# A change to a kernel

A Trainium2 kernel in raw Bass. Each change is traced through the code before it is run; then its result is given, and at the end why.

## The inputs

The reference program's inputs, by name, type and shape:

~~~text
L0_attn_x: float32 [4, 256, 256]
L0_attn_q_kernel: float32 [16, 256, 128]
L0_attn_kv_kernel: float32 [2, 8, 256, 128]
L0_attn_out_kernel: float32 [16, 128, 256]
L0_attn_q_norm_scale: float32 [128]
L0_attn_k_norm_scale: float32 [128]
L0_ffn_w_gate: float32 [256, 1024]
L0_ffn_w_up: float32 [256, 1024]
L0_ffn_w_down: float32 [1024, 256]
L1_attn_W_K: float32 [16, 128, 256]
L1_attn_W_Q: float32 [16, 128, 256]
L1_attn_W_V: float32 [16, 128, 256]
L1_attn_W_O: float32 [256, 2048]
L1_ffn_W1: float32 [1024, 256]
L1_ffn_W2: float32 [256, 1024]
L1_ffn_W3: float32 [1024, 256]
~~~

## The kernel

This version passes the check below. Parts that the changes do not touch are left out, as marked.

~~~python
from contextlib import ExitStack
import concourse.bass as bass
from concourse import mybir
F32 = mybir.dt.float32
F32R = mybir.dt.float32r
# ... lines 6 to 12 stand in the diff
TOK = 1024
TILES = TOK // P
DH = 128
PAIRS = 8
UNITS = 8 * PAIRS
HID = 1024
# ... lines 19 to 24 left out
WA = (1024, 1536)
WA_FFN = 2048
WB = 512
WB_FFN = 1024
FIRST_SLOT, LOOP_FROM, LOOP_STEP, LOOPS, LAST_SLOT = -5, 11, 16, 3, 70
FIRST_TAIL = UNITS - 8 + 7
# ... lines 31 to 36 stand in the diff
    return it is not None or 0 <= c < UNITS
def need(eng, sem, it, c, per=1):
    if it is not None:
        eng.wait_ge(sem, it * (LOOP_STEP * per) + max(c, 1))
    elif c > 0:
        eng.wait_ge(sem, c)
def need_pairs(eng, sem, it, c, per_pair):
    if it is not None:
        eng.wait_ge(sem, it * (2 * per_pair) + c)
    elif c > 0:
        eng.wait_ge(sem, c)
def in_parts(L, it, m):
    return it is not None or FIRST_SPLIT[L] <= m < SPLIT_VALUES
def build(nc, x_in, wa, wax, wb, wdown0, w2t, consts, scales, out):
    with ExitStack() as ctx:
        def sb(name, shape, dt=F32):
            return ctx.enter_context(nc.sbuf_tensor(name, shape, dt))
        def sem(name):
            return ctx.enter_context(nc.semaphore(name))
        bank = [ctx.enter_context(nc.psum_tensor(f"bank{i}", [P, 512], F32)) for i in range(8)]
        S_BANK, PJ_BANK, TQ_BANK, PT_BANK, O_BANK, OP_BANK = 0, 2, 4, 5, 6, 7
        x = sb("x", [P, TILES, D])
# ... lines 59 to 69 stand in the diff
        probs_t = sb("probs_t", [P, 2, 384])
        negmax = sb("negmax", [P, 2, 2])
        rowsum = sb("rowsum", [P, 16, 2])
        rinv = sb("rinv", [P, 16, 2])
        sumsq = sb("sumsq", [P, 2, 3])
        meansq = sb("meansq", [P, 2, 3])
        rms_r = sb("rms_r", [P, TILES, 3])
        cst = sb("cst", [P, 1536])
        scl = sb("scl", [P, 4, DH])
        ident = cst[:, 0:128]
        mask = [cst[:, 768:1152], cst[:, 1152:1536]]
        cos_c = cst[:, 256:512].rearrange("p (i d) -> p i d", i=2)
        sin_c = cst[:, 512:768].rearrange("p (i d) -> p i d", i=2)
        had = cst[:, 128:256]
        zero = sb("zero", [P, 1])
        neg_half = sb("neg_half", [P, TILES])
        ln_stats = sb("ln_stats", [P, 4, 6])
# ... lines 87 to 98 stand in the diff
        turned0 = sb("turned0", [P, 2, 2, 256], F32R)
        sb("rest_of_work", [P, 1536])
        flags = work[:, 0:1024].bitcast(U8).rearrange("p (n t) -> p n t", t=512)
        sums = work[:, 1024:1536].bitcast(U8).rearrange("p (n t) -> p n t", t=512)
        votes = work[:, 1536:2048].bitcast(U8).rearrange("p (n t) -> p n t", t=512)
        flags2, sums2, votes2 = (a.bitcast(U16) for a in (flags, sums, votes))
        encf = [e[:, :, :].rearrange("p h t -> p (h t)").rearrange("p (j t) -> p j t", j=4) for e in enc]
        w2_a = sb("w2_a", [P, 8, D])
        with ExitStack() as first_layer:
            def sb0(name, shape):
                return first_layer.enter_context(nc.sbuf_tensor(name, shape, F32))
            rot_a = sb0("rot_a", [P, 2, 384])
            rot_b = sb0("rot_b", [P, 2, 384])
            cos_t = sb0("cos_t", [P, 2, 3, DH])
            sin_t = sb0("sin_t", [P, 2, 3, DH])
        v_early = sb("v_early", [P, 2, 2, 512], F32R)
        turned = [turned0, sb("turned1", [P, 2, 2, 256], F32R)]
        def v_part(L, part, slot, e):
            if L == 0:
                return b_w[slot][part][:, WB + e * DH:WB + (e + 1) * DH]
            if e < 2:
                return v_early[:, slot, part, e * D:(e + 1) * D]
            return b_w[slot][part][:, WB + (e - 2) * D:WB + (e - 1) * D]
        w2_b = work[:, 0:8 * D].rearrange("p (a d) -> p a d", d=D)
        s_x = [sem(f"x_loaded{i}") for i in range(4)]
        s_ident, s_rope, s_mask = sem("identity_loaded"), sem("rotation_loaded"), sem("masks_loaded")
        s_scl, s_w2 = sem("scales_loaded"), sem("w2_loaded")
        s_zero, s_half, s_scq = (sem(n) for n in ("zero_set", "half_set", "qscale_made"))
# ... lines 127 to 134 stand in the diff
        fnames = ("whi", "w", "gate", "up", "silu", "h", "abs", "cmp", "hs", "hi", "lo", "whi2", "w2", "down", "xadd")
        ff = [{n: sem(f"F{f}_{n}") for n in fnames} for f in range(2)]
        s_late, s_late_hi, s_late_lo = (sem("late_columns_" + n) for n in ("loaded", "high", "low"))
        s_bf, s_hadmm, s_hadev = (sem(n) for n in ("butterfly", "had_product", "w2_made"))
        s_out = sem("stored")
        def ffn_pieces(f):
# ... lines 141 to 143 left out
            ps = first + late[1] if f == 0 else late[0] + late[1] + first
            if f == 1:
                ps += [(f"b{s}", s, c, c) for s in range(2) for c in (0, 512)]
            return ps
        pieces = [ffn_pieces(f) for f in range(2)]
        POOL_PIECES = 2
        def pieces_until(f, last):
            return max(i + 1 for i, p in enumerate(pieces[f]) if p[0] == last)
        def need_pieces(eng, f, last):
            n = pieces_until(f, last)
# ... lines 154 to 157 left out
        def ln_dve_bn(dve, st, t):
            nc.vector.bn_stats(ln_stats[:, t % 4, :], x[:, t, :]).then_inc(ln["stats"], 1)
        def ln_dve_aggr(dve, st, t):
            dve.wait_ge(ln["stats"], 8 * st + t + 1)
            nc.vector.bn_aggr(ln_mv[:, t, :], ln_stats[:, t % 4, :]).then_inc(ln["mv"], 1)
        def ln_dve_ve(dve, st, t):
            dve.wait_ge(ln["mv"], 8 * st + t + 1)
            nc.vector.tensor_scalar(ln_ve[:, t:t + 1], ln_mv[:, t, 1:2], LN_EPS, None, ALU.add).then_inc(ln["ve"], 1)
# ... lines 166 to 169 left out
        def ln_dve_stats_two(dve, st, t):
# ... lines 171 to 174 left out
            nc.vector.tensor_scalar(ln_ve[:, t:t + 2].unsqueeze(2), ln_mv[:, t:t + 2, 1:2], LN_EPS, None,
                                    ALU.add).then_inc(ln["ve"], 2)
        def ln_pool_two(pool, st, t):
            pool.wait_ge(ln["ve"], 8 * st + t + 2)
            nc.gpsimd.tensor_tensor(ln_r[:, t:t + 2], ln_ve[:, t:t + 2], neg_half[:, 0:2], ALU.pow).then_inc(ln["r"], 2)
        def ln_pool(pool, st, t):
            i = 8 * st + t
            pool.wait_ge(ln["ve"], i + 1)
            nc.gpsimd.tensor_tensor(ln_r[:, t:t + 1], ln_ve[:, t:t + 1], neg_half[:, 0:1], ALU.pow).then_inc(ln["r"], 1)
        def ln_dve_scale(dve, st, t):
            i = 8 * st + t
            dve.wait_ge(ln["r"], i + 1)
            if i >= 4:
                dve.wait_ge(ln["turned"], i - 3)
            nc.vector.tensor_scalar(xn[:, t % 4, :], x[:, t, :], ln_mv[:, t, 0:1], ln_r[:, t:t + 1],
                                    ALU.subtract, ALU.mult).then_inc(ln["xn"], 1)
        def ln_pe(pe, st, t, bk):
            i = 8 * st + t
            pe.wait_ge(ln["xn"], i + 1)
            for c in range(NC):
                mm = pe.transpose(bank[bk][:, c * P:(c + 1) * P], xn[:, t % 4, c * P:(c + 1) * P], ident)
            mm.then_inc(ln["turned"], 1)
        def ln_act(act, st, t, bk):
            i = 8 * st + t
            act.wait_ge(ln["turned"], i + 1)
            src = bank[bk][:, 0:D].rearrange("p (c t) -> p c t", c=NC)
            nc.scalar.copy(xT[0][:, :, t * P:(t + 1) * P], src).then_inc(ln["hi"], 1)
        def ln_dve_lo(dve, st, t, bk):
            i = 8 * st + t
            dve.wait_ge(ln["hi"], i + 1)
            src = bank[bk][:, 0:D].rearrange("p (c t) -> p c t", c=NC)
            nc.vector.tensor_tensor(xT[1][:, :, t * P:(t + 1) * P], src, xT[0][:, :, t * P:(t + 1) * P].bitcast(F32),
                                    ALU.subtract).then_inc(ln["lo"], 1)
        def output_bank(m):
# ... lines 209 to 214 stand in the diff
                u = c % 8
                b, hh = u // 2, u % 2
                need(pe, s["max"], it, 2 * c - 2, 2)
                if L == 0:
                    need(pe, s["tqev"], it, c - hh + 2)
# ... lines 220 to 226 stand in the diff
                pe.matmul(ps[:, 128:384], qk[:, q, t0 + 128:t0 + 256], qk[:, k, t0:t0 + 256],
                          start=True, stop=True).then_inc(s["scores"], 1)
        def pe_output(pe, L, it, c):
            s = at[L]
            m = c - 6
            if live(it, m):
                t, slot = m % 8, (m // 8) % 2
                need(pe, s["elo"], it, m - t % 2 + 2)
                if t == 0:
# ... lines 236 to 241 stand in the diff
                    pe.wait_ge(s["tqev" if L == 0 else "vev"], UNITS)
                    if L == 1:
                        pe.wait_ge(s["vlo"], UNITS // 2)
                elif m > SECOND_OUTPUT_FROM:
                    pe.wait_ge(s["opadd"], m - 1)
                else:
                    need(pe, s["opadd"], it, m)
                for h in range(2):
                    for i, (l, r) in enumerate(PASSES):
                        mm = pe.matmul(output_bank(m)[:, h * D:(h + 1) * D], enc[l][:, h, t * P:(t + 1) * P],
                                       b_w[slot][r][:, h * D:(h + 1) * D], start=i == 0, stop=i == 2)
                mm.then_inc(s["op"], 1)
        def pe_turn_probs(pe, L, it, c):
            s = at[L]
            m = c - 2
            if live(it, m):
                need(pe, s["exp"], it, 2 * m + 2, 2)
                need(pe, s["ptev"], it, m)
                if it is not None or m > FIRST_SPLIT[L]:
                    need(pe, s["ptlo"], it, (m if it is not None else min(m, SPLIT_VALUES)) - FIRST_SPLIT[L])
                for j in range(3):
                    mm = pe.transpose(bank[PT_BANK][:, j * P:(j + 1) * P], probs[:, m % 4, j * P:(j + 1) * P], ident)
                mm.then_inc(s["pt"], 1)
        def pe_values(pe, L, it, c):
            s = at[L]
            m = c - 3
            if live(it, m):
                u = m % 8
                b, hh = u // 2, u % 2
                vc = 0 if L == 0 else hh * DH
                need(pe, s["ptev"], it, m + 1)
                need(pe, s["vev"], it, m - hh + 2)
                need(pe, s["elo"], it, m)
                if in_parts(L, it, m):
                    need(pe, s["ptlo"], it, m + 1 - FIRST_SPLIT[L])
                    need_pairs(pe, s["vlo"], it, (m - hh + 2 - FIRST_SPLIT[L]) // 2, 4)
                    for i, (l, r) in enumerate(PASSES):
# ... lines 279 to 287 stand in the diff
            if L == 0:
                m = c + 3
                if live(it, m):
                    need(pe, s["roped"], it, m + 1)
                    need(pe, s["tqev"], it, m)
                    for j in range(3):
                        mm = pe.transpose(bank[TQ_BANK][:, j * P:(j + 1) * P], rot_a[:, m % 2, j * P:(j + 1) * P], ident)
                    mm.then_inc(s["tq"], 1)
        def pe_slot(pe, L, it, c):
# ... lines 297 to 303 left out
                return
            if not (L == 1 and it is None and c < 2):
                pe_scores(pe, L, it, c)
            m = c + 5
            if live(it, m):
# ... lines 309 to 318 stand in the diff
                if L == 0:
# ... lines 320 to 331 stand in the diff
                mm.then_inc(s["proj"], 1)
            pe_output(pe, L, it, c)
            if L == 1:
                m = c + 5
                if live(it, m):
                    t, slot = m % 8, (m // 8) % 2
                    if it is None and m < 8:
                        pe.wait_ge(ln["lo"], 16 + 4 * (m // 4 + 1))
                    need(pe, s["vev"], it, m)
                    need_pairs(pe, s["vlo"], it, (m + 1) // 2, 4)
                    for i, (g, (l, r)) in enumerate([(g, p) for g in range(NC) for p in PASSES]):
                        mm = pe.matmul(bank[TQ_BANK][:, 0:D], xT[l][:, g, t * P:(t + 1) * P],
                                       a_w[slot][r][:, g * 768 + 512:(g + 1) * 768], start=i == 0, stop=i == 5)
                    mm.then_inc(s["vproj"], 1)
# ... lines 346 to 350 left out
        def act_turned(act, L, it, m):
            s = at[L]
            if live(it, m):
                need(act, s["pt"], it, m + 1)
                need(act, s["pv"], it, m - 1)
                if in_parts(L, it, m):
                    nc.scalar.copy(turned[L][:, 0, m % 2, :], bank[PT_BANK][:, 0:256])
                    nc.scalar.copy(probs_t[:, m % 2, 256:384], bank[PT_BANK][:, 256:384]).then_inc(s["ptev"], 1)
                else:
                    nc.scalar.copy(probs_t[:, m % 2, :], bank[PT_BANK][:, 0:384]).then_inc(s["ptev"], 1)
        def act_slot(act, L, it, c):
# ... lines 362 to 365 left out
            if live(it, m):
                u = m % 8
                b, hh = u // 2, u % 2
                need(act, s["pv"], it, m + 1)
                need(act, s["op"], it, m - hh - 6)
                nc.scalar.copy(enc[0][:, hh, b * D:(b + 1) * D], bank[O_BANK][:, 0:D]).then_inc(s["ehi"], 1)
            m = c + 4
            if live(it, m):
# ... lines 374 to 381 stand in the diff
                    nc.scalar.copy(v[:, m // 8 % 2, t, 0:DH], bank[PJ_BANK + m % 2][:, 384:512]).then_inc(s["vev"], 1)
# ... lines 383 to 391 stand in the diff
                    need(act, s["vproj"], it, m + 1)
                    need(act, s["pv"], it, m - t % 2 - 14)
                    if it is None and m == 0:
# ... lines 395 to 403 stand in the diff
                    t = m % 8
                    need(act, s["tq"], it, m + 1)
                    need(act, s["scores"], it, m - t % 2 - 6)
                    nc.scalar.copy(qk[:, 0:3, t * P:(t + 1) * P],
                                   bank[TQ_BANK][:, 0:384].rearrange("p (a t) -> p a t", a=3)).then_inc(s["tqev"], 1)
            if L == 0 and it is None and UNITS - 2 <= c < UNITS:
# ... lines 410 to 412 left out
            if live(it, c):
                need(act, s["pt"], it, c - 3)
                for r, (c0, c1) in enumerate(((0, 128), (128, 384))):
                    need(act, s["max"], it, 2 * c + 1 + r, 2)
                    nc.scalar.activation(probs[:, c % 4, c0:c1], scores[:, c % 2, c0:c1], ACT.Exp,
                                         bias=negmax[:, c % 2, r:r + 1], scale=-1.0,
                                         accum_out=rowsum[:, c % 16, r:r + 1]).then_inc(s["exp"], 1)
# ... lines 420 to 425 left out
        def dve_residual(dve, L, it, c, hh):
            s, m = at[L], c - 7
            if live(it, m):
# ... lines 429 to 434 left out
                nc.vector.scalar_tensor_tensor(out=x[:, m % 8, :], in0=output_bank(m)[:, hh * D:(hh + 1) * D],
                                               scalar=rinv[:, u, r:r + 1], in1=x[:, m % 8, :], op0=ALU.mult,
                                               op1=ALU.add).then_inc(s["opadd" if hh else "opadd0"], 1)
        def dve_enc_lo(dve, L, it, c):
            s, m = at[L], c - 4
            if live(it, m):
                w = m % 8
                need(dve, s["ehi"], it, m + 1)
                dst = slice((w // 2) * D, (w // 2 + 1) * D)
# ... lines 444 to 458 left out
        def dve_maxima(dve, L, it, c):
            s = at[L]
            if live(it, c):
                b, hh = c % 8 // 2, c % 2
                for r, (c0, c1) in enumerate(((0, 128), (128, 384))):
                    scale = rms_r[:, 2 * b + r, hh:hh + 1] if L == 0 else -float(DH) ** -0.5
                    nc.vector.tensor_tensor_reduce(out=scores[:, c % 2, c0:c1], in0=bank[S_BANK + c % 2][:, c0:c1],
                                                   in1=mask[L][:, c0:c1], scale=scale, scalar=HIGH, op0=ALU.add, op1=ALU.min,
                                                   accum_out=negmax[:, c % 2, r:r + 1]).then_inc(s["max"], 1)
        def dve_slot(dve, L, it, c):
# ... lines 469 to 481 left out
                    dve_residual(dve, L, it, c, 1)
                    dve_scores_wait(dve, L, it, c)
                    dve_maxima(dve, L, it, c)
                    dve_rinv(dve, L, it, c)
                return
# ... lines 487 to 506 stand in the diff
                    need(dve, s["radd"], it, m - 1)
                    nc.vector.tensor_tensor(
                        rot_b[:, m % 2, :].rearrange("p (a h d) -> p a h d", a=3, h=2),
                        ps[:, 0:384].rearrange("p (a h d) -> p a h d", a=3, h=2)[:, :, ::-1, :],
                        sin_t[:, t % 2, :, :].rearrange("p a (h d) -> p a h d", h=2), ALU.mult).then_inc(s["rot"], 1)
                    if t % 2 == 0 and (it is not None or m >= FIRST_SPLIT[0]):
                        nc.vector.tensor_tensor(v_part(0, 1, m // 8 % 2, t // 2), ps[:, 384:512],
                                                v_part(0, 0, m // 8 % 2, t // 2).bitcast(F32), ALU.subtract).then_inc(s["vlo"], 1)
        def split(hi, lo, src, eng, s_hi, wait, s_lo):
            nc.gpsimd.tensor_tensor(hi, src, zero[:, 0:1].broadcast_to(list(src.shape)), ALU.add).then_inc(s_hi, 1)
            wait()
            nc.gpsimd.tensor_tensor(lo, src, hi.bitcast(F32), ALU.subtract).then_inc(s_lo, 1)
        def pool_slot(pool, L, it, c):
            s = at[L]
            if L == 0:
                m = c + 3
                if live(it, m):
                    t = m % 8
                    need(pool, s["ms"], it, m + 1)
                    need(pool, s["max"], it, 2 * (m - t % 2) - 12, 2)
                    nc.gpsimd.tensor_tensor(rms_r[:, t, :], meansq[:, m % 2, :], neg_half[:, 0:3], ALU.pow).then_inc(s["rp"], 1)
                    need(pool, s["rot"], it, m + 1)
                    nc.gpsimd.tensor_tensor(rot_a[:, m % 2, :], rot_a[:, m % 2, :], rot_b[:, m % 2, :],
                                            ALU.add).then_inc(s["radd"], 1)
                    need(pool, s["radd"], it, m + 1)
                    need(pool, s["rp"], it, m + 1)
                    nc.gpsimd.tensor_tensor(rot_a[:, m % 2, 256:384], rot_a[:, m % 2, 256:384],
                                            rms_r[:, t, 2:3].broadcast_to([P, DH]), ALU.mult).then_inc(s["roped"], 1)
            m = c + 5
            second = L == 1 and it is None and -2 <= c < 2
            if second or (it is not None or 8 <= m < 64) and m % 2 == 0:
                pair, part = (1, c + 2) if second else (m // 8 + 1, m % 8 // 2)
                w, slot = WA[L] // 4, pair % 2
# ... lines 540 to 546 left out
                cs = slice(part * w, (part + 1) * w)
# ... lines 548 to 551 left out
            if (it is not None or -8 <= m < 56) and m % 2 == 0:
                pair, part = m // 8 + 1, m % 8 // 2
                w, slot = WB // 4, pair % 2
# ... lines 555 to 557 left out
                cs = slice(part * w, (part + 1) * w)
# ... lines 559 to 571 left out
        def pe_gate_up(pe, f, k, tiles=range(4)):
# ... lines 573 to 575 left out
            for j in tiles:
# ... lines 577 to 607 left out
                for up in range(2):
                    ps = bank[2 * r + up]
                    for q, (g, (l, rr)) in enumerate([(g, p) for g in range(NC) for p in PASSES]):
                        c0 = g * HID + up * 512 + j * P
                        mm = pe.matmul(ps[:, :], a_w[t][l][:, c0:c0 + P], xT[rr][:, g, th * 512:(th + 1) * 512],
# ... lines 613 to 622 left out
                            pe.wait_ge(ln["lo"], base + tile - 1)
                        ln_pe(pe, 2 * f + 1, tile, 6 + tile % 2)
        def pe_gate_up_part(pe, half):
            s, cs = ff[0], slice(half * D, (half + 1) * D)
            pe.wait_ge(ln["lo"], 8 + 2 * (half + 1))
            for up in range(2):
                for q, (g, (l, rr)) in enumerate([(g, p) for g in range(NC) for p in PASSES]):
                    c0 = g * HID + up * 512
                    mm = pe.matmul(bank[up][:, cs], a_w[0][l][:, c0:c0 + P], xT[rr][:, g, cs], start=q == 0, stop=q == 5)
# ... lines 632 to 656 left out
        def pe_down(pe, f, k, tiles=range(4)):
            s, L = ff[f], at[f]
            t = k % 2
            for tt in tiles:
# ... lines 661 to 675 left out
                if f == 0:
                    for j in range(4):
                        mm = pe.matmul(bank[6 + d % 2][:, 0:D], hidden(0, k, j)[:, tt * P:(tt + 1) * P],
                                       raw_b[:, t, j * D:(j + 1) * D], start=j == 0, stop=j == 3)
                else:
                    for q, (j, (l, r)) in enumerate([(j, p) for j in range(4) for p in PASSES]):
                        mm = pe.matmul(bank[6 + d % 2][:, 0:D], encf[l][:, j, tt * P:(tt + 1) * P],
# ... lines 683 to 686 left out
        def pe_last_down0(pe, tt):
# ... lines 688 to 690 left out
            for j in range(4):
                if tt == 0:
                    pe.wait_ge(ff[0]["hs"], 12 + j + 1)
                mm = pe.matmul(down_bank(0, 12 + tt)[:, 0:D], hidden(0, 3, j)[:, tt * P:(tt + 1) * P],
                               raw_b[:, 1, j * D:(j + 1) * D], start=j == 0, stop=j == 3)
            mm.then_inc(ff[0]["down"], 1)
        def pe_last_down1(pe):
# ... lines 698 to 700 left out
            for j in range(4):
                pe.wait_ge(s["hi"], 12 + j + 1)
                pe.wait_ge(s["lo"], 12 + j + 1)
                for tt in range(4):
                    for q, (l, r) in enumerate(PASSES):
                        mm = pe.matmul(down_bank(1, 12 + tt)[:, 0:D], encf[l][:, j, tt * P:(tt + 1) * P],
# ... lines 707 to 738 left out
        def act_silu(act, f, i):
            s = ff[f]
            act.wait_ge(s["gate"], i + 1)
            if i >= 2:
                act.wait_ge(s["h"], i - 1)
            nc.scalar.activation(gate[:, i % 2, :], bank[2 * (i % 3)][:, :], ACT.Silu).then_inc(s["silu"], 1)
        def act_ln_gate(act, f):
# ... lines 746 to 748 left out
            ln_act(act, st, 5, 7)
            ln_act(act, st, 6, 6)
            act_silu(act, f, 1)
            ln_act(act, st, 7, 7)
            act_silu(act, f, 2)
# ... lines 754 to 763 stand in the diff
                    ln_act(act, 1, t - 1, PJ_BANK + (t - 1) % 2)
                    if t == 1:
                        act_late_hi(act, 3)
            ln_act(act, 1, 3, PJ_BANK + 1)
            act_piece_hi(act, 0, 0)
# ... lines 769 to 777 left out
        def act_hi(act, k, tiles=range(4)):
            if k == 0:
                act.wait_ge(at[1]["op"], UNITS)
            else:
                act.wait_ge(ff[1]["down"], 4 * k)
            for j in tiles:
                act.wait_ge(ff[1]["h"], 4 * k + j + 1)
                nc.scalar.copy(encf[0][:, j, :], hid[:, k % 2, j, :]).then_inc(ff[1]["hi"], 1)
# ... lines 786 to 854 left out
        def dve_drain0(dve):
# ... lines 856 to 858 left out
            def lo(t):
# ... lines 860 to 933 left out
        def act_piece(act, n):
            hi, _, source = piece_views(act, 0, n)
            nc.scalar.copy(hi, source).then_inc(ff[0]["whi2"], 1)
        def dve_piece(dve, n):
            hi, lo, source = piece_views(dve, 0, n)
# ... lines 939 to 941 left out
        def act_next_a(act):
            act.wait_ge(raw_as[1][0], 16)
            act.wait_ge(ff[0]["up"], 12)
            for part in range(4):
                cs = slice(part * A0, (part + 1) * A0)
                nc.scalar.copy(a_w[0][0][:, cs], raw_a[:, 0, cs]).then_inc(at[1]["a0hi"], 1)
        def dve_next_a(dve, *parts):
            for part in parts:
                cs = slice(part * A0, (part + 1) * A0)
# ... lines 951 to 1015 left out
        def piece_views(eng, f, n):
            what, slot, col, src = pieces[f][n]
            L = at[f]
            if what in ("x0", "x1"):
# ... lines 1020 to 1022 left out
                source, dst = hid_last[:, (2 if f == 0 else 1) * slot + src // 512, :], a_w[slot]
            elif what == "a9":
# ... lines 1025 to 1028 left out
                source, dst = raw_a[:, slot, src:src + 512], a_w[slot]
            else:
# ... lines 1031 to 1034 left out
                dst = b_w[slot]
            return dst[0][:, col:col + 512], dst[1][:, col:col + 512], source
        def pool_piece(pool, f, n):
            hi, lo, source = piece_views(pool, f, n)
            split(hi, lo, source, pool, ff[f]["whi"], lambda: pool.wait_ge(ff[f]["whi"], n + 1), ff[f]["w"])
        def pool_piece_lo(pool, f, n):
            hi, lo, source = piece_views(pool, f, n)
            pool.wait_ge(ff[f]["whi"], n + 1)
            nc.gpsimd.tensor_tensor(lo, source, hi.bitcast(F32), ALU.subtract).then_inc(ff[f]["w"], 1)
        def late_tile(part, j):
            return part.rearrange("p (u c) -> p u c", u=2)[:, :, j * P:(j + 1) * P]
        def act_late_hi(act, j):
            act.wait_ge(s_late, 32)
            src = late_tile(hid_last[:, 0:2, :].rearrange("p j t -> p (j t)"), j)
            nc.scalar.copy(late_tile(a_w[0][0][:, HID:2 * HID], j), src).then_inc(s_late_hi, 1)
        def pool_late_lo(pool, j):
            pool.wait_ge(s_late_hi, j + 1)
            src = late_tile(hid_last[:, 0:2, :].rearrange("p j t -> p (j t)"), j)
            hi = late_tile(a_w[0][0][:, HID:2 * HID], j).bitcast(F32)
            nc.gpsimd.tensor_tensor(late_tile(a_w[0][1][:, HID:2 * HID], j), src, hi, ALU.subtract).then_inc(s_late_lo, 1)
        def act_piece_hi(act, f, n):
            hi, _, source = piece_views(act, f, n)
            nc.scalar.copy(hi, source).then_inc(ff[f]["whi"], 1)
# ... lines 1058 to 1060 left out
                    pool_late_lo(pool, 0)
                if t >= 0:
                    ln_pool(pool, 2 * f + 1, t)
            return tail
        def pool_drain0(pool):
            for t in range(1, 8):
# ... lines 1067 to 1075 stand in the diff
        def pool_head(c):
            if c == -3:
                for t in range(4, 8):
                    ln_pool(nc.gpsimd, 2, t)
            if c == 5:
                nc.gpsimd.wait_ge(s_w2, 16)
                nc.gpsimd.wait_ge(ff[0]["hs"], 16)
            if 5 <= c <= 10:
                n = c - 5
                src, dst = ((w2_a, w2_b), (w2_b, w2_a))[n // 2 % 2]
                h = 4 >> n // 2
                a = src[:, :, :].rearrange("p (g s h) d -> p g s (h d)", s=2, h=h)
                b = dst[:, :, :].rearrange("p (g s h) d -> p g s (h d)", s=2, h=h)
                if n >= 2:
                    nc.gpsimd.wait_ge(s_bf, 2 * (n // 2))
                nc.gpsimd.tensor_tensor(b[:, :, n % 2, :], a[:, :, 0, :], a[:, :, 1, :],
                                        (ALU.add, ALU.subtract)[n % 2]).then_inc(s_bf, 1)
# ... lines 1093 to 1096 left out
        def _(sp):
# ... lines 1098 to 1100 left out
            for L in range(2):
                s = at[L]
                def load_a(it, pair):
                    slot = pair % 2
# ... lines 1105 to 1114 left out
                def load_b(it, pair):
                    slot = pair % 2
# ... lines 1117 to 1164 left out
        def _(pool):
# ... lines 1166 to 1184 left out
            for n in range(5, len(pieces[1])):
                if pieces[1][n][0] == "b1" and pieces[1][n - 1][0] == "b0":
                    pool.wait_ge(ff[1]["lo"], 4)
                pool_piece(pool, 1, n)
        QA = WA[0] // 4
        @block.scalar
        def _(act):
            act.dma_start(cst[:, 0:256], consts[:, 0:256]).then_inc(s_ident, 16)
            act.dma_start(raw_a[:, 0, 0:WA[0]], wa[0][0]).then_inc(raw_as[0][0], 16)
# ... lines 1194 to 1196 left out
            act.wait_ge(raw_as[0][0], 16)
            nc.scalar.copy(a_w[0][0][:, 0:WA[0]], raw_a[:, 0, 0:WA[0]]).then_inc(at[0]["a0hi"], 1)
# ... lines 1199 to 1201 left out
            nc.scalar.copy(sin_t[:, :, 1, :], sin_t[:, :, 0, :]).then_inc(s_second, 1)
            act.wait_ge(s_cos, 1)
            nc.scalar.copy(cos_t[:, :, 1, :], cos_t[:, :, 0, :]).then_inc(s_second, 1)
            for L in range(2):
                def head(c):
# ... lines 1207 to 1218 stand in the diff
                def tail(t):
                    if 2 <= t < 6:
                        if t == 2:
                            act.wait_ge(at[L]["proj"], UNITS)
                            if L == 1:
                                act.wait_ge(at[L]["vproj"], UNITS)
                        ln_act(act, 2 * L + 1, t - 2, PJ_BANK + t % 2)
# ... lines 1226 to 1229 left out
                slots(act, L, act_slot, head, tail)
# ... lines 1231 to 1234 left out
        def _(dve):
# ... lines 1236 to 1239 left out
            dve.wait_ge(at[0]["a0hi"], 1)
            nc.vector.tensor_tensor(a_w[0][1][:, 0:WA[0]], raw_a[:, 0, 0:WA[0]], a_w[0][0][:, 0:WA[0]].bitcast(F32),
                                    ALU.subtract).then_inc(at[0]["a0"], 1)
# ... lines 1243 to 1258 left out
            for L in range(2):
                def tail(t):
# ... lines 1261 to 1270 left out
                    if 2 <= t < 6:
                        ln_dve_lo(dve, st, t - 2, PJ_BANK + t % 2)
# ... lines 1273 to 1276 left out
                def head(c):
                    if L == 0 and c == -4:
                        for t in (2, 3):
                            ln_dve_lo(dve, 0, t, 4 + t)
                        dve.wait_ge(s_x[2], 16)
                        ln_dve_stats_two(dve, 0, 4)
                    elif L == 0 and c == -3:
                        ln_dve_scale(dve, 0, 4)
# ... lines 1285 to 1294 stand in the diff
                        cs = slice((c + 3) * QA, (c + 4) * QA)
                        dve.wait_ge(at[0]["ahi"], c + 4)
                        nc.vector.tensor_tensor(a_w[1][1][:, cs], raw_a[:, 1, cs], a_w[1][0][:, cs].bitcast(F32),
                                                ALU.subtract).then_inc(at[0]["a"], 1)
                    if L == 1 and c == -4:
                        dve_count(dve, 3, 1)
                        dve_keep(dve, 3, 0)
                    elif L == 1 and c == -3:
                        dve_keep(dve, 3, 1)
                    elif L == 1 and c == -2:
                        for t in range(4, 10):
# ... lines 1306 to 1311 left out
                            if t >= 6:
                                ln_dve_lo(dve, 2, t - 2, LN2_BANK[t - 2])
# ... lines 1314 to 1318 left out
        def _(pe):
# ... lines 1320 to 1322 left out
            for L in range(2):
                def head(c):
# ... lines 1325 to 1327 left out
                    elif L == 0 and -3 <= c < 1:
                        pe.wait_ge(ln["lo"], c + 6)
# ... lines 1330 to 1338 left out
                    elif L == 1 and c == -2:
                        pe.wait_ge(ln["lo"], 20)
                        ln_pe(pe, 2, 6, LN2_BANK[6])
                        pe_scores(pe, 1, None, 0)
                        pe.wait_ge(ln["lo"], 21)
                        ln_pe(pe, 2, 7, LN2_BANK[7])
                        pe.wait_ge(ff[0]["xadd"], 16)
                        pe_scores(pe, 1, None, 1)
                def tail(t):
                    if L == 1 and 1 <= t < 5:
                        pe_hadamard(pe, t - 1)
# ... lines 1350 to 1355 stand in the diff
                        ln_pe(pe, 2 * L + 1, t - 1, PJ_BANK + (t - 1) % 2)
                slots(pe, L, pe_slot, head, tail)
                if L == 0:
                    pe_drain0(pe)
                (pe_ffn0, pe_ffn1)[L](pe)
def shape_constants(np):
# ... lines 1362 to 1364 left out
    while had.shape[0] < P:
# ... lines 1366 to 1372 left out
    frac = np.arange(0, DH, 2, dtype=np.float32) / np.float32(DH)
# ... lines 1374 to 1379 left out
def kernel(**inputs):
# ... lines 1381 to 1402 left out
    sq, sk = a["L0_attn_q_norm_scale"], a["L0_attn_k_norm_scale"]
# ... lines 1404 to 1417 left out
~~~

## The check

Each version is built for the chip and then run in the instruction-level simulator with its race detector on. The run must end, and the outputs must be finite and agree with the reference within bounds. A version can fail by a data race, a semaphore race, a deadlock, NaN or inf, wrong values, a read of memory that it has not written, or a refusal by the build. The simulator fills memory that was never written with NaN and refuses most reads of bytes that still belong to an earlier tile. The race detector takes semaphore waits and drains, with what follows from them, as order. Queue order serves between TensorE's matmuls and transposes, except in the row-tile case below; on another engine it does not order a compute instruction's write after an earlier compute instruction's read, whatever the distance. It also counts as data races, when nothing orders them, two engines on one PSUM bank and 32-partition quadrant, reads included; two matmuls from different row tiles of one tiling mode into one bank and quadrant; and two Pool instructions in which different Q7 cores both read or both write the same 16 partitions, the cores being counted from each operand's start partition. A wait on an engine's compute instruction covers its earlier compute instructions. Most reads of SBUF or PSUM bytes last written under another tensor's name are refused, padding included.

## Change 1, to the kernel above

~~~diff
--- before.py
+++ after.py
@@ -6,7 +6,6 @@
 U8, U16 = mybir.dt.uint8, mybir.dt.uint16
 ALU = mybir.AluOpType
 ACT = mybir.ActivationFunctionType
-AX_X = mybir.AxisListType.X
 P = 128
 D = 256
 NC = D // P
@@ -31,6 +30,7 @@
 TAIL_SLOT = UNITS - 4
 SECOND_OUTPUT_FROM, SECOND_OUTPUT_TQ = UNITS - 10, UNITS - 6
 FIRST_SPLIT, SPLIT_VALUES = (8, 0), UNITS - 8
+SPLIT_SCORES = 8
 HI_HI, HI_LO, LO_HI = (0, 0), (0, 1), (1, 0)
 PASSES = (HI_HI, HI_LO, LO_HI)
 def live(it, c):
@@ -59,11 +59,36 @@
         xT = [sb("xT_hi", [P, NC, TOK], F32R), sb("xT_lo", [P, NC, TOK], F32R)]
         xn = sb("xn", [P, 4, D])
         raw_a = sb("raw_a", [P, 2, 1536])
-        raw_b = sb("raw_b", [P, 2, WB_FFN])
         a_w = [[sb(f"a_{part}{s}", [P, WA_FFN], F32R) for part in ("hi", "lo")] for s in range(2)]
         b_w = [[sb(f"b_{part}{s}", [P, WB_FFN], F32R) for part in ("hi", "lo")] for s in range(2)]
-        qk = sb("qk", [P, 4, TOK])
-        v = sb("v", [P, 2, TILES, 2 * DH])
+        with ExitStack() as whole:
+            def sb1(name, shape):
+                return whole.enter_context(nc.sbuf_tensor(name, shape, F32))
+            gate = sb1("gate", [P, 2, 512])
+            last = sb1("hid_last", [P, 4, 512])
+            raw_b = sb1("raw_b", [P, 2, WB_FFN])
+            v = sb1("v", [P, 2, TILES, 2 * DH])
+            qk = sb1("qk", [P, 4, TOK])
+        k_gate = sb("k_gate", [P, 2, 512], F32R)
+        sb("hid_last_first", [P, 1024])
+        k_last = sb("k_last", [P, 2, 512], F32R)
+        sb("raw_b_first0", [P, 512])
+        k_raw0 = sb("k_raw0", [P, 512], F32R)
+        sb("raw_b_first1", [P, 512])
+        k_raw1 = sb("k_raw1", [P, 512], F32R)
+        sb("v_first", [P, 1024])
+        k_v = sb("k_v", [P, 2, 512], F32R)
+        sb("v_second", [P, 2048])
+        sb("qk_first", [P, 2048])
+        q_parts = sb("q_parts", [P, 4, 512], F32R)
+        qk1 = qk[:, :, :].rearrange("p a t -> p (a t)").rearrange("p (s w x) -> p s w x", s=2, w=4)
+        def q_part(part, hh):
+            return q_parts[:, 2 * hh + part, :]
+        def k_part(part, hh, half):
+            return ((k_gate[:, 0, :], k_gate[:, 1, :]), (k_last[:, 0, :], k_last[:, 1, :]),
+                    (k_raw0[:, :], k_raw1[:, :]), (k_v[:, 0, :], k_v[:, 1, :]))[2 * hh + part][half]
+        def v_plain(L, slot, t):
+            return v[:, slot, t // 2 if L == 1 and slot == 0 else t, :]
         enc = [sb("enc_hi", [P, 2, TOK], F32R), sb("enc_lo", [P, 2, TOK], F32R)]
         scores = sb("scores", [P, 2, 384])
         probs = sb("probs", [P, 4, 384])
@@ -87,12 +112,10 @@
         ln_mv = sb("ln_mv", [P, TILES, 2])
         ln_ve = sb("ln_ve", [P, TILES])
         ln_r = sb("ln_r", [P, TILES])
-        gate = sb("gate", [P, 2, 512])
-        squares = gate[:, 0, 0:384]
         hid = qk[:, :, :].rearrange("p (b h) t -> p b (h t)", b=2).rearrange("p b (j t) -> p b j t", j=4)
         mag = v[:, 0, :, :].rearrange("p t d -> p (t d)").rearrange("p (j t) -> p j t", j=4)
         hid_late = [v[:, 1, :, :].rearrange("p t d -> p (t d)").rearrange("p (j t) -> p j t", j=4),
-                    sb("hid_last", [P, 4, 512])]
+                    last]
         hid_last = hid_late[1]
         with ExitStack() as feed_forward:
             work = feed_forward.enter_context(nc.sbuf_tensor("work", [P, 2560], F32))
@@ -127,8 +150,8 @@
         s_sin, s_cos, s_second = (sem(n) for n in ("sin_made", "cos_made", "second_head_tables"))
         ln = {n: sem("ln_" + n) for n in ("stats", "mv", "ve", "r", "xn", "turned", "hi", "lo")}
         names = ("scores", "max", "exp", "rinv", "pt", "ptev", "pv", "ehi", "elo", "op", "opadd0", "opadd",
-                 "proj", "vproj", "qkev", "vev", "sq", "ss", "ms", "rp", "rot", "radd", "roped", "tq", "tqev",
-                 "a0hi", "a0", "ahi", "a", "bhi", "b", "ptlo", "vlo")
+                 "proj", "vproj", "qkev", "vev", "sq", "ms", "rp", "rot", "radd", "roped", "tq", "tqev",
+                 "a0hi", "a0", "ahi", "a", "bhi", "b", "ptlo", "vlo", "qklo")
         at = [{n: sem(f"L{L}_{n}") for n in names} for L in range(2)]
         raw_as = [[sem(f"L{L}_raw_a{s}") for s in range(2)] for L in range(2)]
         raw_bs = [[sem(f"L{L}_raw_b{s}") for s in range(2)] for L in range(2)]
@@ -209,6 +232,18 @@
             if m < SECOND_OUTPUT_FROM or m % 2:
                 return bank[OP_BANK]
             return bank[TQ_BANK if m >= SECOND_OUTPUT_TQ else PJ_BANK]
+        def pe_scores1(pe, it, c, b, hh):
+            s, ps = at[1], bank[S_BANK + c % 2]
+            q, k, ts = 2 * hh, 2 * hh + 1, slice(b * P, (b + 1) * P)
+            pe.matmul(ps[:, 0:128], qk1[:, 0, q, ts], qk1[:, 0, k, ts], start=True, stop=True)
+            if it is not None or c >= SPLIT_SCORES:
+                k0 = b % 2 * D
+                for i, (l, r) in enumerate(PASSES):
+                    mm = pe.matmul(ps[:, 128:384], q_part(l, hh)[:, ts], k_part(r, hh, b // 2)[:, k0:k0 + D],
+                                   start=i == 0, stop=i == 2)
+            else:
+                mm = pe.matmul(ps[:, 128:384], qk1[:, 1, q, ts], qk1[:, :, k, ts], start=True, stop=True)
+            mm.then_inc(s["scores"], 1)
         def pe_scores(pe, L, it, c):
             s = at[L]
             if live(it, c):
@@ -220,7 +255,10 @@
                     q, k = hh, 2
                 else:
                     need(pe, s["qkev"], it, c - u + 4 * (b // 2) + 2 * hh + 2)
-                    q, k = 2 * hh, 2 * hh + 1
+                    if it is not None or c >= SPLIT_SCORES:
+                        need(pe, s["qklo"], it, c - u + 4 * (b // 2) + 2 * hh + 2 - SPLIT_SCORES)
+                    pe_scores1(pe, it, c, b, hh)
+                    return
                 ps = bank[S_BANK + c % 2]
                 t0 = b * D
                 pe.matmul(ps[:, 0:128], qk[:, q, t0:t0 + 128], qk[:, k, t0:t0 + 128], start=True, stop=True)
@@ -236,6 +274,8 @@
                     need_pairs(pe, s["b"], it, 4 * (m // 8 + 1), 4)
                 if m == SECOND_OUTPUT_FROM:
                     pe.wait_ge(s["rot" if L == 0 else "qkev"], UNITS - 1)
+                    if L == 1:
+                        pe.wait_ge(s["qklo"], UNITS - 1 - SPLIT_SCORES)
                     if L == 0:
                         pe.wait_ge(s["vlo"], (UNITS - FIRST_SPLIT[0]) // 2)
                 elif m == SECOND_OUTPUT_TQ:
@@ -279,9 +319,9 @@
                         pe.matmul(bank[O_BANK][:, 0:256], v_part(L, l, m // 8 % 2, b)[:, vc:vc + DH], turned[L][:, r, m % 2, :],
                                   start=i == 0, stop=False, skip_group_check=True)
                 else:
-                    pe.matmul(bank[O_BANK][:, 0:256], v[:, m // 8 % 2, 2 * b, vc:vc + DH], probs_t[:, m % 2, 0:256],
+                    pe.matmul(bank[O_BANK][:, 0:256], v_plain(L, m // 8 % 2, 2 * b)[:, vc:vc + DH], probs_t[:, m % 2, 0:256],
                               start=True, stop=False, skip_group_check=True)
-                pe.matmul(bank[O_BANK][:, 128:256], v[:, m // 8 % 2, 2 * b + 1, vc:vc + DH], probs_t[:, m % 2, 256:384],
+                pe.matmul(bank[O_BANK][:, 128:256], v_plain(L, m // 8 % 2, 2 * b + 1)[:, vc:vc + DH], probs_t[:, m % 2, 256:384],
                           start=False, stop=True, skip_group_check=True).then_inc(s["pv"], 1)
         def pe_turn_heads(pe, L, it, c):
             s = at[L]
@@ -309,10 +349,11 @@
                 t, slot = m % 8, (m // 8) % 2
                 if t == 0:
                     if it is None and m == 0:
-                        pe.wait_ge(s["a0"], 1 if L == 0 else 4)
+                        if L == 1:
+                            pe.wait_ge(s["a0"], 4)
                     else:
                         need_pairs(pe, s["a"], it, 4 * (m // 8), 4)
-                if it is None and m < 8:
+                if it is None and m < 8 and (L == 1 or m >= 2):
                     ready = m + 1 if L == 0 else 4 * (m // 4 + 1)
                     pe.wait_ge(ln["lo"], 16 * L + ready)
                 ps = bank[PJ_BANK + m % 2]
@@ -320,12 +361,22 @@
                     need(pe, s["rot"], it, m - 1)
                     if m % 2 == 0 and (it is not None or m - 2 >= FIRST_SPLIT[0]):
                         need_pairs(pe, s["vlo"], it, (m - FIRST_SPLIT[0]) // 2, 4)
-                    for i, (g, (l, r)) in enumerate([(g, p) for g in range(NC) for p in PASSES]):
+                    order = [(g, p) for g in range(NC) for p in PASSES]
+                    if it is None and m < 2:
+                        order = [(g, p) for p in PASSES for g in range(NC)]
+                    for i, (g, (l, r)) in enumerate(order):
+                        if it is None and m < 2 and g == 0:
+                            for part, sem in (((l, r) == HI_HI, s["a0hi"]), ((l, r) == HI_LO, s["a0"])):
+                                if part:
+                                    pe.wait_ge(sem, 1)
+                            pe.wait_ge(ln["lo" if l else "hi"], m + 1)
                         mm = pe.matmul(ps[:, :], xT[l][:, g, t * P:(t + 1) * P], a_w[slot][r][:, g * 512:(g + 1) * 512],
                                        start=i == 0, stop=i == 5)
                 else:
                     half, w = t // 4, t % 4
                     need(pe, s["qkev"], it, m - 1)
+                    if it is not None or m - 2 >= SPLIT_SCORES:
+                        need(pe, s["qklo"], it, m - 1 - SPLIT_SCORES)
                     for i, (g, (l, r)) in enumerate([(g, p) for g in range(NC) for p in PASSES]):
                         mm = pe.matmul(ps[:, :], a_w[slot][l][:, g * 768 + w * P:g * 768 + (w + 1) * P],
                                        xT[r][:, g, half * 512:(half + 1) * 512], start=i == 0, stop=i == 5)
@@ -374,8 +425,10 @@
                 t = m % 8
                 need(act, s["proj"], it, m + 1)
                 if L == 0:
-                    need(act, s["ss"], it, m)
-                    nc.scalar.activation(squares, bank[PJ_BANK + m % 2][:, 0:384], ACT.Square).then_inc(s["sq"], 1)
+                    need(act, s["ms"], it, m - 1)
+                    for a in range(3):
+                        nc.scalar.activation(gate[:, m % 2, a * DH:(a + 1) * DH], bank[PJ_BANK + m % 2][:, a * DH:(a + 1) * DH], ACT.Square,
+                                             accum_out=sumsq[:, m % 2, a:a + 1]).then_inc(s["sq"], 1)
                     need(act, s["pv"], it, m - t % 2 - 14)
                     if t % 2 == 0 and (it is not None or m >= FIRST_SPLIT[0]):
                         nc.scalar.copy(v_part(0, 0, m // 8 % 2, t // 2), bank[PJ_BANK + m % 2][:, 384:512])
@@ -383,9 +436,19 @@
                 else:
                     half, w = t // 4, t % 4
                     need(act, s["scores"], it, m - t + 4 * half - 4)
-                    if it is None and m in (0, 2):
-                        act.wait_ge(ff[0]["down"], 4 + 2 * m)
-                    nc.scalar.copy(qk[:, w, half * 512:(half + 1) * 512], bank[PJ_BANK + m % 2][:, :]).then_inc(s["qkev"], 1)
+                    if it is None and m == 0:
+                        act.wait_ge(ff[0]["down"], 8)
+                    src = bank[PJ_BANK + m % 2][:, :].rearrange("p (b s d) -> p s b d", b=2, s=2)
+                    dst = qk1[:, :, w, half * D:(half + 1) * D].rearrange("p s (b d) -> p s b d", b=2)
+                    if it is None and m < SPLIT_SCORES:
+                        nc.scalar.copy(dst, src).then_inc(s["qkev"], 1)
+                    else:
+                        nc.scalar.copy(dst[:, 0, :, :], src[:, 0, :, :])
+                        if w % 2 == 0:
+                            hi = q_part(0, w // 2)[:, half * D:(half + 1) * D].rearrange("p (b d) -> p b d", b=2)
+                            nc.scalar.copy(hi, src[:, 1, :, :]).then_inc(s["qkev"], 1)
+                        else:
+                            nc.scalar.copy(k_part(0, w // 2, half), bank[PJ_BANK + m % 2][:, :]).then_inc(s["qkev"], 1)
                     if it is None and m == 3:
                         ln_act(act, 2, 6, LN2_BANK[6])
                         ln_act(act, 2, 7, LN2_BANK[7])
@@ -395,9 +458,13 @@
                         act.wait_ge(ff[0]["cmp"], 12)
                     elif it is None and m == 8:
                         act.wait_ge(ff[0]["down"], 12)
-                    if t % 2 == 0:
-                        nc.scalar.copy(v_part(1, 0, m // 8 % 2, t // 2), bank[TQ_BANK][:, 0:D])
-                    nc.scalar.copy(v[:, m // 8 % 2, t, :], bank[TQ_BANK][:, 0:D]).then_inc(s["vev"], 1)
+                    src = bank[TQ_BANK][:, 0:D]
+                    if t % 2 == 0 and m // 8 % 2 == 0:
+                        nc.scalar.copy(v_part(1, 0, m // 8 % 2, t // 2), src).then_inc(s["vev"], 1)
+                    else:
+                        if t % 2 == 0:
+                            nc.scalar.copy(v_part(1, 0, m // 8 % 2, t // 2), src)
+                        nc.scalar.copy(v_plain(1, m // 8 % 2, t), src).then_inc(s["vev"], 1)
             if L == 0:
                 m = c + 2
                 if live(it, m):
@@ -487,20 +554,28 @@
             m = c + 4
             if live(it, m):
                 t = m % 8
+                if L == 1 and (it is not None or m >= SPLIT_SCORES):
+                    need(dve, s["qkev"], it, m + 1)
+                    half, w = t // 4, t % 4
+                    if w % 2 == 0:
+                        cs = slice(half * D, (half + 1) * D)
+                        parts = [q_part(i, w // 2)[:, cs].rearrange("p (b d) -> p b d", b=2) for i in range(2)]
+                        src = bank[PJ_BANK + m % 2][:, :].rearrange("p (b s d) -> p s b d", b=2, s=2)[:, 1, :, :]
+                    else:
+                        parts = [k_part(i, w // 2, half) for i in range(2)]
+                        src = bank[PJ_BANK + m % 2][:, :]
+                    nc.vector.tensor_tensor(parts[1], src, parts[0].bitcast(F32), ALU.subtract).then_inc(s["qklo"], 1)
                 if L == 1 and t % 2 == 0:
                     need(dve, s["vev"], it, m + 1)
                     nc.vector.tensor_tensor(v_part(1, 1, m // 8 % 2, t // 2), bank[TQ_BANK][:, 0:D],
                                             v_part(1, 0, m // 8 % 2, t // 2).bitcast(F32), ALU.subtract).then_inc(s["vlo"], 1)
                 if L == 0:
                     ps = bank[PJ_BANK + m % 2]
-                    need(dve, s["sq"], it, m + 1)
-                    nc.vector.reduce_sum(sumsq[:, m % 2, :], squares.rearrange("p (a d) -> p a d", a=3),
-                                         AX_X).then_inc(s["ss"], 1)
                     need(dve, s["vev"], it, m + 1)
                     need(dve, s["tq"], it, m - 1)
                     nc.vector.tensor_tensor(rot_a[:, m % 2, :], ps[:, 0:384],
                                             cos_t[:, t % 2, :, :].rearrange("p a d -> p (a d)"), ALU.mult)
-                    need(dve, s["ss"], it, m + 1)
+                    need(dve, s["sq"], it, 3 * m + 3, 3)
                     need(dve, s["rp"], it, m - 1)
                     nc.vector.tensor_scalar(meansq[:, m % 2, :], sumsq[:, m % 2, :], 1.0 / DH, RMS_EPS,
                                             ALU.mult, ALU.add).then_inc(s["ms"], 1)
@@ -754,10 +829,7 @@
             act_silu(act, f, 3)
         def act_drain0(act):
             for t in range(4):
-                if t < 2:
-                    act_slot(act, 0, None, UNITS + t)
-                elif t < 4:
-                    act_slot(act, 0, None, UNITS + t)
+                act_slot(act, 0, None, UNITS + t)
                 if t == 0:
                     act_late_hi(act, 2)
                 else:
@@ -1067,9 +1139,10 @@
                 if t < 4:
                     pool.wait_ge(ln["xn"], 8 + t)
                     pool_late_lo(pool, t)
+                elif t in (5, 6):
+                    pool.wait_ge(ln["xn"], 8 + t)
+                    pool_piece_lo(pool, 0, t - 5)
                 ln_pool(pool, 1, t)
-            pool_piece_lo(pool, 0, 0)
-            pool_piece_lo(pool, 0, 1)
         def pool_head0(c):
             if c in (-3, -2):
                 ln_pool_two(nc.gpsimd, 0, 10 + 2 * c)
@@ -1207,12 +1280,13 @@
                     if L == 0 and c == -4:
                         for t in (2, 3):
                             ln_act(act, 0, t, 4 + t)
-                        act.wait_ge(raw_as[0][1], 16)
-                        for part in range(4):
-                            cs = slice(part * QA, (part + 1) * QA)
-                            nc.scalar.copy(a_w[1][0][:, cs], raw_a[:, 1, cs]).then_inc(at[0]["ahi"], 1)
                     elif L == 0 and -2 <= c < 2:
                         ln_act(act, 0, c + 6, 6 + c % 2)
+                    if L == 0 and -3 <= c < 1:
+                        if c == -3:
+                            act.wait_ge(raw_as[0][1], 16)
+                        cs = slice((c + 3) * QA, (c + 4) * QA)
+                        nc.scalar.copy(a_w[1][0][:, cs], raw_a[:, 1, cs]).then_inc(at[0]["ahi"], 1)
                     elif L == 1 and c == -2:
                         for t in (4, 5):
                             ln_act(act, 2, t, LN2_BANK[t])
@@ -1285,10 +1359,11 @@
                         ln_dve_scale(dve, 0, 5)
                         dve.wait_ge(s_x[3], 16)
                         ln_dve_stats_two(dve, 0, 6)
-                    elif L == 0 and -2 <= c < 2:
-                        ln_dve_lo(dve, 0, c + 6, 6 + c % 2)
+                        ln_dve_lo(dve, 0, 4, 6)
+                    elif L == 0 and -2 <= c < 1:
                         if c < 0:
                             ln_dve_scale(dve, 0, c + 8)
+                        ln_dve_lo(dve, 0, c + 7, 6 + (c + 1) % 2)
                     if L == 0 and c == -1:
                         dve.wait_ge(s_mask, 16)
                     if L == 0 and -3 <= c < 1:
@@ -1350,6 +1425,8 @@
                     if 1 <= t < 5:
                         if t == 1:
                             pe.wait_ge(at[L]["rot" if L == 0 else "qkev"], UNITS)
+                            if L == 1:
+                                pe.wait_ge(at[L]["qklo"], UNITS - SPLIT_SCORES)
                             pe.wait_ge(at[L]["opadd"], SECOND_OUTPUT_TQ - 1)
                         elif t >= 3:
                             pe.wait_ge(ln["lo"], 8 * (2 * L + 1) + t - 2)
~~~

### Trace

1. Hunks in diff order.
 - `AX_X` goes; `SPLIT_SCORES = 8` arrives.
 - `gate`, `hid_last`, `raw_b`, `v`, `qk` are allocated under `whole`, released, and overlaid by `k_gate`, `k_last`, `k_raw0/1`, `k_v`, `q_parts` and fillers.
 - `squares` is removed; semaphore `ss` goes and `qklo` comes.
 - `pe_scores1` is new; layer 1 scores use it, with `qklo` waits.
 - The output bank wait gains `qklo`; `pe_values` uses `v_plain`.
 - The first two L0 projections wait per pass (`a0hi`, `a0`, ln `hi`, ln `lo`).
 - ACT squares use `accum_out=sumsq`, with `sq` counting three per unit.
 - ACT qk eviction is split; V eviction is packed; DVE writes low parts.
 - `act_drain0` is merged; the pool pieces in `pool_drain0` move inside its loop.
 - The ACT head spreads the `a_w[1]` copies over c = -3..0.
 - The DVE head moves `ln_dve_lo` of tiles 4..7 one slot earlier.
 - The PE tail waits for `qklo` 56.

2. Overlay sizes in floats. Old: 1024+2048+2048+4096+4096 = 13312. New: `k_gate` 1024, filler 1024, `k_last` 1024, four 512 blocks, 1024, `k_v` 1024, 2048, 2048, `q_parts` 2048, total 13312. So `k_last` is `hid_last[:,2:4]`, `k_raw0/1` are columns 512:1024 of each `raw_b` slot, `k_v` is `v[:,0,4:8]`, and `q_parts` is the second half of `qk`.

3. Can L1's first pair read bytes under a wrong name? For m < 8 ACT writes `qk1` (both s) under `qk`, and scores c < 8 read `qk1`. From c = 8 the code reads `qk1[:,0]`, `q_part` and `k_part`, all written by ACT or DVE for m >= 8. The names agree.

4. Does m=8 overwrite `qk1[:,1]` while scores of pair 0 read it? ACT waits `scores` >= 8-0+0-4 = 4, so c = 0..3 are done; these read x 0:256, the part overwritten. For m=12 the wait is 8. DVE's low write waits `qkev` m+1, which carries that order.

5. `qklo` counts: after unit m it is m-7. Projection m+2 asks `m - 1 - SPLIT_SCORES` with m+2, giving m-7. Scores c=8 ask 2 (unit 9), scores c=13 ask 16-8 = 8 (unit 15). The final wait `UNITS - SPLIT_SCORES` is 56, the exact total. `SECOND_OUTPUT_FROM` asks 55, unit 62, the last even user of bank 2. These counts agree.

6. V packing: slot 0 keeps only odd t in `v[:,0,0:4]`. Does anything read an even tile of it? The unsplit branch runs in L1 only for m >= 56, pair 7, slot 1, where `v_plain` is unpacked and ACT still writes even tiles. Nothing does. The first `hid` overwrite now waits `down` 8 at m=0, covering both old waits (4 and 8).

7. Are `k_raw0/1` free until the last scores? The sync-engine lines that load `raw_b` are left out, so this stays open.

8. L0 squares: ACT unit m waits `ms` m-1, so unit m-2 has read `sumsq[:, m%2]`. DVE waits `sq` 3m+3 with per=3. The removed `ss` waits have replacements. `sq` precedes `vev` on ACT, and DVE reads the bank after `vev`, so the bank has no overlap.

9. First projections: HI_HI waits `a0hi` 1 and ln `hi` m+1, HI_LO waits `a0`, LO_HI waits ln `lo` m+1. Each operand read has its wait; the loop variable `sem` is local to `pe_slot`.

10. `a_w[1]` copies: ACT head c=-3 makes `ahi` 1, c=0 makes 4; DVE waits `c + 4` = 1..4 in the same heads. That matches.

11. The moved DVE low parts. ACT's line is unchanged: `elif L == 0 and -2 <= c < 2: ln_act(act, 0, c + 6, 6 + c % 2)`, so tiles 4,5,6,7 come in ACT heads -2,-1,0,1. DVE now does tile 4 in head -3 and `ln_dve_lo(dve, 0, c + 7, 6 + (c + 1) % 2)` for tiles 5,6,7 in heads -2,-1,0. Banks match: 6,7,6,7. But `ln_dve_lo` does `dve.wait_ge(ln["hi"], i + 1)`, so each DVE head c now waits on ACT head c+1. Must ACT's slot in between wait for DVE?

12. First trip, DVE head -3, `hi` >= 5. ACT must pass `act_slot(-3)`, m=1: `proj` 2 from PE slot -4, and `ms` 0, no wait. PE's tile 4 needs `xn` 5, issued earlier in this DVE head. It proceeds.

13. DVE head -2, `hi` >= 6. `act_slot(-2)`: `proj` 3, `ms` 1 (DVE slot -4), `tq` 1 through `roped` 1, whose `rot` 1 is also from DVE slot -4. It proceeds.

14. DVE head -1, `hi` >= 7. `act_slot(-1)`, m=3: `proj` 4 with `rot` 2, and `ms` 2, both from DVE slot -3; `tq` 2 likewise. It proceeds. No softmax unit is live yet.

15. DVE head 0, tile 7, `hi` >= 8. The eighth `hi` comes only from ACT head 1, behind `act_slot(0)`. There `live(None, 0)` is true and the exp runs: `need(act, s["max"], it, 2 * c + 1 + r, 2)` waits `max` >= 1. `max` is incremented only by `dve_maxima`, called with c in `dve_slot`, so unit 0's increment belongs to DVE slot 0. That slot is behind DVE head 0.
 DVE waits for ACT head 1; ACT waits for DVE slot 0. A cycle.

16. Could the order inside the left-out `slots` open it? With each slot before its head, DVE head 0 follows slot 0, but ACT head 1 then follows `act_slot(1)`, which waits `max` >= 3 from DVE slot 1, still behind DVE head 0. Both orders close the cycle. The old code had DVE tile 7 in head 1, beside ACT's tile 7, where no slot lay between. The Trainium skill calls the ScalarE and VectorE queues strict FIFO, so neither can step over its blocked wait. The main-path call of `dve_maxima` is left out; the printed tail call uses the same c.

17. Weighing: the overlays, counts and banks traced above agree, and the `raw_b` load stays unseen and would matter only in layer 1. The cycle at slot 0 of layer 0 follows from fixed waits and does not depend on timing, so it should be met first. The forecast is a hang near the start, with DVE held on ln `hi` 8 and ACT on `max` 1.

Verdict before the run: it deadlocks (chance of passing: 12 in 100).

### Result

The version deadlocked.

~~~text
DeadlockException: Deadlock detected!
simulate(): machine quiescent with 14 timeline(s) still parked — deadlock:
  Core 0: DVE waits for ACT, ACT waits for DVE.
  The program has branches, so an instruction said to be still to come may never run.
  Core 0: DVE is stuck at I-2828 (TensorTensor, kernel.py:229): ln_hi (Sem121) is 6 and must be >= 7. ACT I-995 (TensorCopy, kernel.py:224) would add 1, but comes 2 instructions after I-991, where ACT is stuck; 25 more instructions would add to it.
  Core 0: ACT is stuck at I-991 (Activation, kernel.py:484): L0_max (Sem124) is 0 and must be >= 1. DVE I-8717 (ISA, kernel.py:532) would add 1, but comes 5 instructions after I-2828, where DVE is stuck; 63 more instructions would add 
~~~

## Trying a fix

Steps 15 and 16 found this kind of cycle, but named tile 7. The message has DVE at `ln_hi` 6 of 7, which is tile 6, asked for in DVE head -1 by `ln_dve_lo(dve, 0, c + 7, 6 + (c + 1) % 2)`. ACT copies tile 6 in head 0. Its copy I-995 comes two instructions after the exp I-991 of `act_slot(0)`, so each slot precedes its head. That exp needs `L0_max` 1 from DVE slot 0, behind DVE head -1. Step 14 missed this. The change moved the DVE tiles one head earlier and left ACT's. A repair has to bring ACT's tiles 4 to 7 into heads -3 to 0 too. Moving DVE back would also break the cycle, but would undo the change. The message's last line is cut.

~~~diff
--- before.py
+++ after.py
@@ -1281,6 +1281,6 @@
                         for t in (2, 3):
                             ln_act(act, 0, t, 4 + t)
-                    elif L == 0 and -2 <= c < 2:
-                        ln_act(act, 0, c + 6, 6 + c % 2)
+                    elif L == 0 and -3 <= c < 1:
+                        ln_act(act, 0, c + 7, 6 + (c + 1) % 2)
                     if L == 0 and -3 <= c < 1:
                         if c == -3:
~~~

Tile 6's copy now follows `act_slot(-1)`, which needs no maximum; tile 7's follows `act_slot(0)`, whose maxima come from DVE slot 0, ahead of DVE head 0. Banks stay 6, 7, 6, 7. PE's wait `c + 6` in heads -3 to 0 likely precedes tile `c + 7`, so its transposes should arrive in the same heads. The remaining risk lies in later code that the hang hid: the overlays, the unseen `raw_b` loads and the moved pool pieces. Chance of passing: 77 in 100.

The patched version passed the check.

The run confirms that with ACT's tiles 4 to 7 a head earlier the check passes; it was not run on a chip. The patch cures the cycle and gives up nothing of the change. "A repair has to" is too strong: tiles 6 and 7 alone closed a cycle, and DVE could move back. That "would undo the change" only in one part. PE's `c + 7` rested on a left-out line.

## Why change 1 failed

The deciding rule is in-order issue: the Trainium skill's TensorE page calls the ScalarE and VectorE queues strict FIFO, so neither engine can pass a blocked wait to reach the instruction that the other needs. In the original kernel DVE's call for tiles 4 to 7 stood at `c + 6` in the same heads as ACT's, so no ACT slot lay between. A chip would hang as well (not run).

The trace in hindsight. The forecast of a deadlock was right. Steps 11 and 15 found the kind of cycle, one trip late.

Step 12 "ACT must pass `act_slot(-3)`", step 13 `act_slot(-2)` and step 14 `act_slot(-1)`: in the failing version ACT must also pass slots -2, -1 and 0 in turn. The "It proceeds" of steps 12 and 13 holds all the same, since `ln_hi` reached 6; that of step 14 does not. Step 14 "No softmax unit is live yet": unit 0 is live in `act_slot(0)`, and DVE stops. Step 15 "That slot is behind DVE head 0": slot 0 comes before head 0 but behind head -1. Step 17 "ln `hi` 8": it is 7; `max` 1 is right.

Step 16 tried the true order but missed the earlier cycle; it and step 15 rested on the left-out `slots`, whose order the message settles. Step 7's `raw_b` doubt stays open as to the lines; the patched version keeps that overlay and passes.

To carry over. When a consumer's wait is moved earlier, list each wait that its producer on another in-order engine must pass first, under every order that the printed code leaves open, and check that none needs, directly or through a third engine, an instruction behind the moved wait.
